# Multi-head graph attention layer followed by a normalised-adjacency layer

A Trainium2 kernel in raw Bass, and a series of changes to it. Each change is traced through the code, then its result is given.

The kernel handles 2048 nodes as NT = 16 tiles of 128 partitions, with KC = 4 contraction chunks and H = 16 heads of DH = 32 columns. A prologue builds the projected features `SEQ` and the mask `MT`; an attention loop over heads writes hidden values back into `SEQ`; an output product with ELU and a row normalisation gives `X1`; two products with the adjacency panels and a second normalisation give the output. Each engine has its own program of peeled tiles and `Fori` rounds that take two tiles or heads, one per buffer slot `u`. Counting semaphores order the engines: an engine that produces tile t mostly brings its semaphore to t + 1, a writer that reuses one of two slots mostly waits for t - 1, and each DMA adds 16. `Steps` counts the marks an engine waits on for its own earlier instructions.

## The inputs

The reference program's inputs, by name, type and shape:

~~~text
x: float32 [2048, 512]
adj: float32 [2048, 2048]
L0_gnn_W_seq: float32 [512, 512]
L0_gnn_a1: float32 [32]
L0_gnn_a2: float32 [32]
L0_gnn_W_out: float32 [512, 512]
L0_gnn_b_out: float32 [512]
~~~

## The kernel

This version passes the check below. Parts that the changes do not touch are left out, as marked.

~~~python
import numpy as np
import concourse.bass as bass
from concourse import mybir
from contextlib import ExitStack
def gat_then_normalised_adjacency(nc, x, adj, w_seq, a1, a2, w_out, b_out, out, s1_rows, nonempty_row):
    f32, bf16, f16 = mybir.dt.float32, mybir.dt.bfloat16, mybir.dt.float16
    ALU, ACT, AX = mybir.AluOpType, mybir.ActivationFunctionType, mybir.AxisListType
    P = 128
    N, D = x.shape
    NT = N // P
    H = 16
    DH = D // H
    DV = DH + 1
    KC = D // P
    SLOPE = 0.2
    EPS = 1e-5
    BIG = 2.0 ** 60
    SPLIT = 2.0 ** 11
    UNSPLIT = 1.0 / SPLIT
    TOP = 2.0 ** 14
    XS = 2.0 ** 9
    ZS = 2.0 ** 4
    NG = 8
    NZ = 4
    DIRECT = (3, 7, 11, 15)
    NV = NT - len(DIRECT)
    IB = 3
    NB = -(-NT // IB)
    HALF = NT // 2
    ACTZ = [j for j in range(NT) if j not in DIRECT]
    AT_SUMS, AT_HIGH, AT_LOW, AT_HID = 5, 8, 10, 13
    assert (2 * NV) % NZ == 0 and (2 * NT) % NG == 0
    ctx = ExitStack()
    with ctx:
        def sb(name, shape, dt):
            return ctx.enter_context(nc.sbuf_tensor(name, shape, dt))
        def sem(name):
            return ctx.enter_context(nc.semaphore(name))
        MT = sb("MT", [P, NT, N], bf16)
        SEQ = sb("SEQ", [P, NT, H, DV], f32)
        X1 = SEQ[:, :, :, :].rearrange("p t h d -> p t (h d)")
        RG = sb("RG", [P, 8192], f32)
        adj_f = RG[:, 0:2 * N].rearrange("p (u n) -> p u n", u=2)
        G = RG[:, :].bitcast(bf16).rearrange("p (s n) -> p s n", s=NG)
        XH = RG[:, :].bitcast(f16).rearrange("p (l t d) -> p l t d", l=2, t=NT)
        RZ = sb("RZ", [P, 8192], f32)
        ZH = RZ[:, :].bitcast(f16).rearrange("p (l t d) -> p l t d", l=2, t=NT)
        Z = RZ[:, 0:4096].bitcast(bf16).rearrange("p (s n) -> p s n", s=NZ)
# ... lines 49 to 51 left out
        WS = RZ[:, 4096:6144].rearrange("p (k d) -> p k d", k=KC)
        xs = RZ[:, 6144:7168].rearrange("p (u d) -> p u d", u=2)
        xT = RZ[:, 7168:8192].rearrange("p (u d) -> p u d", u=2)
        WO = RZ[:, 4096:6144].rearrange("p (k d) -> p k d", k=KC)
# ... lines 56 to 59 left out
        PNB = 2 * NT * 6 * DV
        RP = sb("RP", [P, 3 * NT * P], f32)
        assert PNB // 2 + NT * 5 * DV <= 3 * NT * P
        PN = RP[:, 0:PNB // 2].bitcast(f16).rearrange("p (u t c d) -> p u t c d", u=2, t=NT, c=6)
        o = PNB // 2
        T = RP[:, o:o + NT * 2 * DV].rearrange("p (t e d) -> p t e d", t=NT, e=2)
# ... lines 66 to 68 left out
        ND = RP[:, o:o + NT * DV].rearrange("p (t d) -> p t d", t=NT)
        APN = RP[:, 0:2 * NT * P].rearrange("p (u t i) -> p u t i", u=2, t=NT)
# ... lines 71 to 73 left out
        BB = W5[:, 0, :]
        HC = W5[:, 2:4, :]
# ... lines 76 to 82 left out
        NEB = sb("NEB", [P, N], bf16)
        TAB = sb("TAB", [P, 6, H, NT], f32)
        S1, S2, EE, FF, AA, BBT = (TAB[:, i] for i in range(6))
        VMT = T[:, :, 0, 0:H]
        VM = sb("VM", [P, H], f32)
        C2 = sb("C2", [P, H], f32)
        RV = sb("RV", [P, H], f32)
        red = sb("red", [P, 2, H], f32)
        KB = sb("KB", [P, 2, NT], f32)
        RS = sb("RS", [P, 2], f32)
        ROW = sb("ROW", [P, NT], f32)
        EMP = sb("EMP", [P, NT], f32)
        DINV = sb("DINV", [P, NT], f32)
        DSX = sb("DSX", [P, NT], f32)
        DSZ = sb("DSZ", [P, NT], f32)
        DSL = sb("DSL", [P, NT], f32)
        NEr = sb("NEr", [NT, P], bf16)
        RD = sb("RD", [P, NT], f32)
        AV = sb("AV", [P, 2, DH], f32)
        WA = sb("WA", [P, KC, 2 * H], f32)
# ... lines 103 to 107 left out
        RMAX = bass.bass_isa.ReduceOp.max
        pb = [ctx.enter_context(nc.psum_tensor(f"bank{i}", [P, 512], f32)) for i in range(8)]
# ... lines 110 to 130 left out
        act = sem("act_step")
        vm_done = sem("vm_done")
        red_done = sem("red_done")
        allred = sem("allred")
# ... lines 135 to 163 left out
        xr_in = [sem(f"xr_in{u}") for u in range(2)]
        hT_ps = sem("hT_ps")
        hT_sb = sem("hT_sb")
        o_ps = sem("o_ps")
        xm_done = sem("xm_done")
        v_added = sem("v_added")
        ex_done = sem("ex_done")
        var_done = sem("var_done")
# ... lines 172 to 179 left out
        yv_done = sem("yv_done")
        zh_done = sem("zh_done")
        zl_done = sem("zl_done")
        pan_done = sem("pan_done")
        o2_ps = sem("o2_ps")
        ol_done = sem("ol_done")
        var2_done = sem("var2_done")
        rstd2_done = sem("rstd2_done")
        ov_done = sem("ov_done")
        out_ready = sem("out_ready")
        out_st = [sem(f"out_st{u}") for u in range(2)]
        class Steps:
            def __init__(self, s):
                self.s, self.n, self.made = s, 0, 0
            def mark(self, ins):
                ins.then_inc(self.s, 1)
                self.n = self.n + 1
                self.made = self.made + 1
            def wait(self, eng):
                eng.wait_ge(self.s, self.n)
            def enter(self, i, start, per):
                self.base, self.start, self.per, self.made = self.n, start, per, 0
                self.n = i * per + (self.base - start * per)
            def leave(self, end):
                assert self.made == self.per
                self.n = self.base + (end - self.start) * self.per
        block = ctx.enter_context(nc.Block())
        DS = bass.ds
        def sums(b, n):
            return pb[b][:, 0:n * 4 * DV].rearrange("p (i e l d) -> p i e l d", i=n, e=2, l=2)
        @block.sync
        def _(sp):
            sp.dma_start(WS, w_seq.rearrange("(k p) d -> p k d", p=P)).then_inc(wseq_in, 16)
            for i, a in enumerate((a1, a2)):
                sp.dma_start(AV[:, i, :], a.rearrange("(o d) -> o d", o=1).broadcast_to([P, DH])).then_inc(a_in, 16)
            def load_x(t, u):
                sp.dma_start(xs[:, u, :], x[DS(t * P, P), :]).then_inc(x_in[u], 16)
            def load_adj(t, u):
                sp.dma_start(adj_f[:, u, :], adj[DS(t * P, P), :]).then_inc(adj_in[u], 16)
            for u in range(2):
                load_x(u, u)
                load_adj(u, u)
            with sp.Fori(1, NT // 2) as p:
                for u in range(2):
                    t = p * 2 + u
                    sp.wait_ge(xT_ps, t - 1)
# ... lines 226 to 233 left out
            def load_s1(h, u):
                sp.dma_start(S1B[:, u, :], s1_rows[DS(h, 1), :].broadcast_to([P, N])).then_inc(s1b_in[u], 16)
# ... lines 236 to 239 left out
            sp.dma_start(NEB[:, :], nonempty_row.rearrange("(o n) -> o n", o=1).broadcast_to([P, N])).then_inc(ne_in, 16)
            with sp.Fori(1, H // 2) as p:
                for u in range(2):
                    h = p * 2 + u
# ... lines 244 to 250 left out
            def load_xr(t, u):
                sp.dma_start(xr[:, u, :], x[DS(t * P, P), :]).then_inc(xr_in[u], 16)
            def load_ap(t, u):
                sp.dma_start(APN[:, u, :, :],
                             adj.rearrange("(t p) i -> p t i", p=P)[:, :, DS(t * P, P)]).then_inc(ap_in[u], 16)
# ... lines 256 to 260 left out
            for u in range(2):
                load_ap(u, u)
            with sp.Fori(1, NT // 2) as p:
                for u in range(2):
                    t = p * 2 + u
                    sp.wait_ge(var_done, t - 1)
                    load_xr(t, u)
            with sp.Fori(1, NT // 2) as p:
                for u in range(2):
                    t = p * 2 + u
                    sp.wait_ge(s2_done, t - 1)
                    load_ap(t, u)
            with sp.Fori(0, NT // 2) as p:
                for u in range(2):
                    t = p * 2 + u
# ... lines 276 to 280 left out
        def _(gp):
# ... lines 282 to 290 left out
            for m, one in ((idf, 1.0), (idb, 1.0), (id2, 2.0)):
                gp.affine_select(out=m[:, :], in_=m[:, :], compare_op=ALU.not_equal, fill=one, base=0,
                                 pattern=[[-1, P]], channel_multiplier=1).then_inc(consts, 1)
            gp.wait_ge(red_done, 2)
            gp.partition_all_reduce(VM[:, :], red[:, 0, :], P, RMAX).then_inc(allred, 1)
            gp.partition_all_reduce(C2[:, :], red[:, 1, :], P, RMAX).then_inc(allred, 1)
            def prep(h, u, first=False):
                if not (first and u == 0):
                    gp.wait_ge(pn_ready, h)
                if not first:
                    gp.wait_ge(g_used, h * NT + (NG - NT))
                    gp.wait_ge(z_ready, h * NV - NV)
                    gp.wait_ge(g_ready, h * NT - NT)
                gp.tensor_copy(KB[:, u, :], S2[:, DS(h, 1), :].rearrange("p o t -> p (o t)")).then_inc(kb_ready, 1)
                seq_h = SEQ[:, :, DS(h, 1), :].rearrange("p t o d -> p t (o d)")
                for e, tab in enumerate((EE, FF)):
                    w = tab[:, DS(h, 1), :].rearrange("p o t -> p (o t)").unsqueeze(2).broadcast_to([P, NT, DV])
                    gp.tensor_tensor(V2[:, :, e, :], seq_h, w, ALU.mult).then_inc(v2_ready, 1)
            def combine(h, first=False):
                gp.wait_ge(bank_free, h * NB + 2 * NB)
                for e, tab in enumerate((AA, BBT)):
                    w = tab[:, DS(h, 1), :].rearrange("p o t -> p (o t)").unsqueeze(2).broadcast_to([P, NT, DV])
                    own.mark(gp.tensor_tensor(T[:, :, e, :], T[:, :, e, :], w, ALU.mult))
                own.wait(gp)
                if not first:
                    gp.wait_ge(hid_done, h)
                gp.tensor_tensor(ND[:, :, :], T[:, :, 0, :], T[:, :, 1, :], ALU.add).then_inc(comb_ready, 1)
# ... lines 318 to 324 left out
            own_per = 4
            with gp.Fori(1, H // 2 - 1) as p:
                own.enter(p, 1, own_per)
                for u in range(2):
# ... lines 329 to 335 left out
            def rstd_of(t, u, ready, done):
                gp.wait_ge(ready, t + 1)
                gp.tensor_tensor(rstd[:, u:u + 1], vps[:, u:u + 1], mhalf[:, 0:1], ALU.pow).then_inc(done, 1)
            def x_minus_1(t, u):
                gp.wait_ge(xr_in[u], (t - u) * 8 + 16)
                gp.tensor_tensor(xr[:, u, :], xr[:, u, :], mone[:, :].broadcast_to([P, D]), ALU.add).then_inc(xm_done, 1)
# ... lines 342 to 351 left out
            rstd_of(1, 1, var_done, rstd_done)
            with gp.Fori(1, NT // 2) as p:
                for u in range(2):
                    x_minus_1(p * 2 + u, u)
                    rstd_of(p * 2 + u, u, var_done, rstd_done)
            with gp.Fori(0, NT // 2) as p:
                for u in range(2):
                    rstd_of(p * 2 + u, u, var2_done, rstd2_done)
        @block.tensor
        def _(pe):
            mm, tr = nc.tensor.matmul, nc.tensor.transpose
            pe.wait_ge(consts, 6)
            def x_transpose(t, u):
                pe.wait_ge(x_in[u], (t - u) * 8 + 16)
                for k in range(KC):
                    last = tr(pb[u][:, k * P:(k + 1) * P], xs[:, u, k * P:(k + 1) * P], idf[:, :])
                last.then_inc(xT_ps, 1)
            def seq_product(t, u, bank_used=True, bank4_used=True, wa=False):
                pe.wait_ge(xT_sb, t + 1)
                if bank_used:
                    pe.wait_ge(seq_sb, t - 1)
                for k in range(KC):
                    last = mm(pb[2 + u][:, :], xT[:, u, k * P:(k + 1) * P], WS[:, k, :], start=(k == 0), stop=(k == KC - 1))
                last.then_inc(seq_ps, 1)
                if wa:
                    pe.wait_ge(wa_done, 1)
                if bank4_used:
                    pe.wait_ge(s_sb, t)
                for k in range(KC):
                    last = mm(pb[4][:, 0:2 * H], xT[:, u, k * P:(k + 1) * P], WA[:, k, :], start=(k == 0), stop=(k == KC - 1))
                last.then_inc(s_ps, 1)
            def mask_tiles(t, u, banks_used=True):
                pe.wait_ge(adjb_done, t + 1)
                for j in range(NT):
                    last = mm(pb[7][:, j:j + 1], adj_b[:, u, j * P:(j + 1) * P], ones[:, 0:1], start=False, stop=True,
                              skip_group_check=True)
                last.then_inc(col_ps, 1)
                pe.wait_ge(mask_done, t + 1)
                for half, (ps, evacuated, bank) in enumerate(((mtA_ps, mtA_sb, 5), (mtB_ps, mtB_sb, 6))):
                    if banks_used:
                        pe.wait_ge(evacuated, t)
                    bk = pb[bank][:, :].bitcast(bf16)
                    for jj in range(HALF):
# ... lines 395 to 399 left out
            pe.wait_ge(wseq_in, 16)
            seq_product(0, 0, False, False, wa=True)
            x_transpose(1, 1)
            mask_tiles(0, 0, False)
            seq_product(1, 1, False)
            x_transpose(2, 0)
            mask_tiles(1, 1)
            with pe.Fori(1, NT // 2 - 1) as p:
                for u in range(2):
                    t = p * 2 + u
# ... lines 410 to 428 left out
            pe.sem_inc(g_used, NG)
            with pe.Fori(0, H // 2) as p:
                for u in range(2):
                    h = p * 2 + u
                    pe.wait_ge(pn_ready, h + 1)
                    for j in range(NT):
                        s = (u * NT + j) % NG
                        pe.wait_ge(g_ready, h * NT + (j + 1))
                        for i in range(NT):
# ... lines 438 to 443 left out
                            last = mm(pb[bank][:, c + 2 * DV:c + 4 * DV], MT[:, j, i * P:(i + 1) * P],
                                      PN[:, u, j, 4:6, :].rearrange("p c d -> p (c d)"),
                                      start=False, stop=(j == NT - 1), skip_group_check=True)
                        last.then_inc(g_used, 1)
            pe.wait_ge(hid_done, H)
            pe.wait_ge(wout_in, 16)
            def hid_transpose(t, u):
                for k in range(KC):
                    last = tr(pb[u][:, k * P:(k + 1) * P], HC[:, u, k * P:(k + 1) * P], idf[:, :])
                last.then_inc(hT_ps, 1)
            def out_product(t, u, bank_used=True):
                pe.wait_ge(hT_sb, t + 1)
                if bank_used:
                    pe.wait_ge(v_added, t - 1)
                for k in range(KC):
                    last = mm(pb[2 + u][:, :], hT[:, u, k * P:(k + 1) * P], WO[:, k, :], start=(k == 0), stop=(k == KC - 1))
                last.then_inc(o_ps, 1)
            def hid_wait(t):
                pe.wait_ge(hc_done, t + 1)
            for t in range(2):
                hid_wait(t)
                hid_transpose(t, t)
            out_product(0, 0, False)
            hid_wait(2)
            hid_transpose(2, 0)
            out_product(1, 1, False)
            with pe.Fori(1, NT // 2 - 1) as p:
                for u in range(2):
                    hid_wait(p * 2 + (u + 1))
# ... lines 473 to 477 left out
            out_product(NT - 1, 1)
            def product(t, u, free, free_at, ready, moving, done, each=None):
                if free is not None:
                    pe.wait_ge(free, free_at)
                pe.wait_ge(ready, t + 1)
                for j in range(NT):
                    if each is not None:
                        pe.wait_ge(each, j + 1)
                    for l in range(2):
                        last = mm(pb[4 + 2 * u + l][:, :], S2P[:, u, j, :], moving[:, l, j, :],
                                  start=(j == 0), stop=(j == NT - 1))
                last.then_inc(done, 1)
            product(0, 0, bank_free, (H + 1) * NB, s2_done, XH, y_ps, each=xl_done)
            product(1, 1, None, 0, s2_done, XH, y_ps)
            with pe.Fori(1, NT // 2) as p:
                for u in range(2):
                    t = p * 2 + u
                    product(t, u, yv_done, t - 1, s2_done, XH, y_ps)
            product(0, 0, yv_done, NT - 1, pan_done, ZH, o2_ps, each=zl_done)
            product(1, 1, yv_done, NT, pan_done, ZH, o2_ps)
            with pe.Fori(1, NT // 2) as p:
                for u in range(2):
                    t = p * 2 + u
                    product(t, u, ov_done, t - 1, pan_done, ZH, o2_ps)
        @block.scalar
        def _(sc):
            A = nc.scalar.activation
            def cast_adj(t, u, fresh=False):
                sc.wait_ge(adj_in[u], (t - u) * 8 + 16)
                if not fresh:
                    sc.wait_ge(col_ps, t - 1)
                    sc.wait_ge(mask_done, t - 1)
                A(adj_b[:, u, :], adj_f[:, u, :], ACT.Copy, accum_out=RS[:, u:u + 1]).then_inc(adjb_done, 1)
            def evacuate(t, u):
                sc.wait_ge(seq_ps, t + 1)
                A(SEQ[:, DS(t, 1), :, 0:DH].rearrange("p o h d -> p (o h) d"),
                  pb[2 + u][:, :].rearrange("p (h d) -> p h d", d=DH), ACT.Copy).then_inc(seq_sb, 1)
                sc.wait_ge(mtA_ps, t + 1)
                A(MT[:, 0:HALF, DS(t * P, P)],
                  pb[5][:, :].bitcast(bf16).rearrange("p (j i) -> p j i", i=P), ACT.Copy).then_inc(mtA_sb, 1)
            cast_adj(0, 0, True)
            cast_adj(1, 1, True)
            evacuate(0, 0)
            with sc.Fori(1, NT // 2) as p:
                for u in range(2):
                    cast_adj(p * 2 + u, u)
                    evacuate(p * 2 + (u - 1), 1 - u)
            evacuate(NT - 1, 1)
            for k in range(KC):
                sc.wait_ge(s1T_ps, k + 1)
                A(s1T[:, k * 512:(k + 1) * 512], pb[k][0:H, :], ACT.Copy, scale=-BIG).then_inc(s1T_sb, 1)
            sc.wait_ge(texp_in, 1)
            A(FF, EE, ACT.Exp, scale=SLOPE).then_inc(act, 1)
            A(AA, AA, ACT.Exp, scale=1.0 - SLOPE).then_inc(act, 1)
            A(BBT, BBT, ACT.Exp, scale=SLOPE - 1.0).then_inc(act, 1)
            sc.wait_ge(act, 3)
            A(EE, EE, ACT.Exp).then_inc(texp_out, 1)
            def low_sums(h, first=False):
                sc.wait_ge(g_used, h * NT + (NT + NG))
                if not first:
                    sc.wait_ge(comb_ready, h)
                for b in range(NB):
                    n = min(IB, NT - b * IB)
                    A(T[:, b * IB:b * IB + n, :, :], sums(b, n)[:, :, :, 1, :], ACT.Copy, scale=UNSPLIT).then_inc(lo_out, 1)
            def high_operands(h, u):
                sc.wait_ge(v2_ready, h * 2 + 2)
                A(PN[:, u, :, 0:5:4, :], V2[:, :, :, :], ACT.Copy, scale=UNSPLIT).then_inc(hi_ready, 1)
            def att_head(h, u, lows=2, first=False, last=False):
                sc.wait_ge(s1b_in[u], (h - u) * 8 + 16)
                sc.wait_ge(kb_ready, h + 1)
# ... lines 548 to 563 left out
            att_head(1, 1, lows=1)
            with sc.Fori(1, H // 2 - 1) as p:
                for u in range(2):
                    att_head(p * 2 + u, u)
            att_head(H - 2, 0)
            att_head(H - 1, 1, last=True)
            low_sums(H - 1)
            def move_hT(t, u, fresh=False):
                sc.wait_ge(hT_ps, t + 1)
                if not fresh:
                    sc.wait_ge(o_ps, t - 1)
                A(hT[:, u, :], pb[u][:, :], ACT.Copy).then_inc(hT_sb, 1)
            def copy_hid(t, u, fresh=False):
                if not fresh:
                    sc.wait_ge(hT_ps, t - 1)
                A(HC[:, u, :].rearrange("p (h d) -> p h d", d=DH),
                  SEQ[:, DS(t, 1), :, 0:DH].rearrange("p o h d -> p (o h) d"), ACT.Copy).then_inc(hc_done, 1)
            def elu_exp(t, u):
                sc.wait_ge(v_added, t + 1)
                A(ee[:, u, :], vv[:, u, :], ACT.Exp).then_inc(ex_done, 1)
            def high_x(t, u):
                sc.wait_ge(v2x_done, t + 1)
                A(XH[:, 0, DS(t, 1), :].rearrange("p o d -> p (o d)"), v2x[:, u, :], ACT.Copy, scale=UNSPLIT).then_inc(xh_done, 1)
            sc.wait_ge(g_ready, H * NT)
            sc.wait_ge(hid_done, H)
            sc.wait_ge(g_used, H * NT + NG)
            copy_hid(0, 0, True)
            copy_hid(1, 1, True)
            move_hT(0, 0, True)
            copy_hid(2, 0)
            move_hT(1, 1, True)
            def first_layer(t, u, n=None):
                if n is None or n < NT - 1:
                    move_hT(t + 1, 1 - u)
                if n is None or n < NT - 2:
                    copy_hid(t + 2, u)
                if n is None or n < NT:
                    elu_exp(t, u)
                if n is None or n >= 2:
                    high_x(t - 2, u)
            elu_exp(0, 0)
            first_layer(1, 1, 1)
            with sc.Fori(1, NT // 2 - 1) as p:
                for u in range(2):
                    first_layer(p * 2 + u, u)
            for t in range(NT - 2, NT + 2):
                first_layer(t, t % 2, t)
            def low_y(t, u, fresh=False):
                sc.wait_ge(y_ps, t + 1)
                if not fresh:
                    sc.wait_ge(yv_done, t - 1)
                A(lw[:, u, :], pb[5 + 2 * u][:, :], ACT.Copy, scale=DSL[:, DS(t, 1)]).then_inc(yl_done, 1)
            def high_z(t, u):
                sc.wait_ge(yv_done, t + 1)
                A(ZH[:, 0, DS(t, 1), :].rearrange("p o d -> p (o d)"), yw[:, u, :], ACT.Copy, scale=UNSPLIT).then_inc(zh_done, 1)
            sc.wait_ge(xl_done, NT)
            for u in range(2):
                low_y(u, u, True)
                high_z(u, u)
            with sc.Fori(1, NT // 2) as p:
                for u in range(2):
                    low_y(p * 2 + u, u)
                    high_z(p * 2 + u, u)
            def low_o(t, u, free, free_at):
                sc.wait_ge(o2_ps, t + 1)
                sc.wait_ge(free, free_at)
                A(lw[:, u, :], pb[5 + 2 * u][:, :], ACT.Copy, scale=UNSPLIT / ZS).then_inc(ol_done, 1)
            for u in range(2):
                low_o(u, u, yv_done, NT)
            with sc.Fori(1, NT // 2) as p:
                for u in range(2):
                    low_o(p * 2 + u, u, ov_done, p * 2 + (u - 1))
        @block.vector
        def _(ve):
            V = nc.vector
# ... lines 639 to 647 left out
            V.memset(KB[:, :, :], 0.0).then_inc(wa_done, 1)
            def move_xT(t, u, fresh=False):
                ve.wait_ge(xT_ps, t + 1)
                if not fresh:
                    ve.wait_ge(s_ps, t - 1)
                V.tensor_copy(xT[:, u, :], pb[u][:, :]).then_inc(xT_sb, 1)
            def prologue_tile(t, u, fresh=False, more=True, more_fresh=False):
                ve.wait_ge(adjb_done, t + 1)
                own.mark(V.tensor_scalar(EMP[:, DS(t, 1)], RS[:, u:u + 1], 0.0, None, ALU.is_equal))
                V.tensor_copy(ROW[:, DS(t, 1)], RS[:, u:u + 1]).then_inc(row_done, 1)
                own.wait(ve)
                if not fresh:
                    ve.wait_ge(mtB_ps, t - 1)
                V.tensor_scalar(mask_b[:, u, :], adj_b[:, u, :], EMP[:, DS(t, 1)], None, ALU.max).then_inc(mask_done, 1)
                ve.wait_ge(s_ps, t + 1)
                V.tensor_copy(TAB[:, 0:2, :, DS(t, 1)].rearrange("p e h o -> p e (h o)"),
                              pb[4][:, 0:2 * H].rearrange("p (e h) -> p e h", e=2)).then_inc(s_sb, 1)
                if more:
                    move_xT(t + 1, 1 - u, more_fresh)
                ve.wait_ge(seq_sb, t + 1)
                V.tensor_reduce(VMT[:, DS(t, 1), :].rearrange("p o h -> p (o h)"),
                                SEQ[:, DS(t, 1), :, 0:DH].rearrange("p o h d -> p (o h) d"), AX.X, ALU.max,
                                apply_absolute_value=True).then_inc(vm_done, 1)
                ve.wait_ge(mtB_ps, t + 1)
                V.tensor_copy(MT[:, HALF:NT, DS(t * P, P)],
                              pb[6][:, :].bitcast(bf16).rearrange("p (j i) -> p j i", i=P)).then_inc(mtB_sb, 1)
            move_xT(0, 0, True)
            prologue_tile(0, 0, fresh=True, more_fresh=True)
            prologue_tile(1, 1, fresh=True)
            with ve.Fori(1, NT // 2 - 1) as p:
                own.enter(p, 1, 2)
                for u in range(2):
                    prologue_tile(p * 2 + u, u)
                own.leave(NT // 2 - 1)
            prologue_tile(NT - 2, 0)
            prologue_tile(NT - 1, 1, more=False)
            ve.wait_ge(vm_done, NT)
            V.tensor_reduce(red[:, 0, :], VMT.rearrange("p t h -> p h t"), AX.X, ALU.max).then_inc(red_done, 1)
            ve.wait_ge(s_sb, NT)
# ... lines 687 to 694 left out
            own.wait(ve)
            V.tensor_scalar(DINV[:, :], ROW[:, :], 1e-30, None, ALU.max).then_inc(deg_done, 1)
            ve.wait_ge(allred, 2)
            c2b = C2[:, :].unsqueeze(2).broadcast_to([P, H, NT])
            own.mark(V.tensor_scalar(VM[:, :], VM[:, :], 1e-30, None, ALU.max))
            own.mark(V.tensor_tensor(EE, S2, c2b, ALU.subtract))
            own.mark(V.tensor_tensor(AA, S1, c2b, ALU.add))
# ... lines 702 to 705 left out
            own.wait(ve)
            V.tensor_scalar(S2, S2, BIG, None, ALU.mult).then_inc(texp_in, 1)
            own.mark(V.tensor_copy(SEQ[:, :, :, DH], VM[:, :].unsqueeze(1).broadcast_to([P, NT, H])))
            own.mark(V.reciprocal(RV[:, :], VM[:, :]))
            own.wait(ve)
            own.mark(V.tensor_scalar(RV[:, :], RV[:, :], TOP * SPLIT, None, ALU.mult))
            own.wait(ve)
            rvb = RV[:, :].unsqueeze(2).broadcast_to([P, H, NT])
# ... lines 714 to 718 left out
            def low_operands(h, u):
                ve.wait_ge(hi_ready, h + 1)
                own.mark(V.scalar_tensor_tensor(PN[:, u, :, 1, :], PN[:, u, :, 0, :], -SPLIT, V2[:, :, 0, :], ALU.mult, ALU.add))
                own.mark(V.scalar_tensor_tensor(PN[:, u, :, 5, :], PN[:, u, :, 4, :], -SPLIT, V2[:, :, 1, :], ALU.mult, ALU.add))
                own.wait(ve)
                V.tensor_scalar(PN[:, u, :, 2:4, :].rearrange("p t c d -> p t (c d)"),
                                PN[:, u, :, 4:6, :].rearrange("p t c d -> p t (c d)"), -1.0, None, ALU.mult).then_inc(pn_ready, 1)
            def high_sums(h):
                for b in range(NB):
                    n = min(IB, NT - b * IB)
                    ve.wait_ge(lo_out, h * NB + (b + 1))
                    V.tensor_tensor(T[:, b * IB:b * IB + n, :, :], sums(b, n)[:, :, :, 0, :], T[:, b * IB:b * IB + n, :, :],
                                    ALU.add).then_inc(bank_free, 1)
            def hidden_head(h):
                ve.wait_ge(comb_ready, h + 1)
                own.mark(V.reciprocal(RD[:, :], ND[:, :, DH]))
                own.wait(ve)
                V.scalar_tensor_tensor(SEQ[:, :, DS(h, 1), 0:DH].rearrange("p t o d -> p t (o d)"), ND[:, :, 0:DH],
                                       VM[:, DS(h, 1)], RD[:, :].unsqueeze(2).broadcast_to([P, NT, DH]),
                                       ALU.mult, ALU.mult).then_inc(hid_done, 1)
            def att_head(h, u, first=False, last=False):
                ve.wait_ge(s1b_in[u], (h - u) * 8 + 16)
                ve.wait_ge(kb_ready, h + 1)
# ... lines 742 to 764 left out
            own.wait(ve)
            V.tensor_scalar(DSX[:, :], DINV[:, :], XS * SPLIT, None, ALU.mult).then_inc(dscale, 1)
            V.tensor_scalar(DSZ[:, :], DINV[:, :], 0.5 / XS * ZS * SPLIT, None, ALU.mult).then_inc(dscale, 1)
            V.tensor_scalar(DSL[:, :], DINV[:, :], 0.5 / XS * ZS, None, ALU.mult).then_inc(dscale, 1)
            ve.wait_ge(dscale, 3)
            with ve.Fori(1, H // 2 - 1) as p:
                own.enter(p, 1, 6)
                for u in range(2):
                    att_head(p * 2 + u, u)
                own.leave(H // 2 - 1)
            att_head(H - 2, 0)
            att_head(H - 1, 1, last=True)
            high_sums(H - 1)
            hidden_head(H - 1)
            ve.wait_ge(bb_in, 16)
            def norm_stats(src, u, done, between):
                own.mark(V.bn_stats(bst[:, u, :], src))
                own.wait(ve)
                between()
                own.mark(V.bn_aggr(mv[:, u, :], bst[:, u, :]))
                own.wait(ve)
                V.tensor_scalar(vps[:, u:u + 1], mv[:, u, 1:2], EPS, None, ALU.add).then_inc(done, 1)
            def add_bias(t, u):
                ve.wait_ge(o_ps, t + 1)
                V.tensor_tensor(vv[:, u, :], pb[2 + u][:, :], BB, ALU.add).then_inc(v_added, 1)
            def low_x(t, u):
                ve.wait_ge(xh_done, t + 1)
                xt = lambda l: XH[:, l, DS(t, 1), :].rearrange("p o d -> p (o d)")
                V.scalar_tensor_tensor(xt(1), xt(0), -SPLIT, v2x[:, u, :], ALU.mult, ALU.add).then_inc(xl_done, 1)
            def elu_and_add(t, u, between):
                ve.wait_ge(v_added, t + 1)
                ve.wait_ge(xm_done, t + 1)
                own.mark(V.scalar_tensor_tensor(rr[:, u, :], vv[:, u, :], 0.0, xr[:, u, :], ALU.max, ALU.add))
                own.wait(ve)
                ve.wait_ge(ex_done, t + 1)
                own.mark(V.scalar_tensor_tensor(rr[:, u, :], ee[:, u, :], 1.0, rr[:, u, :], ALU.min, ALU.add))
                own.wait(ve)
                norm_stats(rr[:, u, :], u, var_done, between)
            def normalise(t, u):
                ve.wait_ge(rstd_done, t + 1)
                ve.wait_ge(hc_done, t + 1)
                x1 = X1[:, DS(t, 1), 0:D].rearrange("p o d -> p (o d)")
                own.mark(V.tensor_scalar(x1, rr[:, u, :], mv[:, u, 0:1], rstd[:, u:u + 1], ALU.subtract, ALU.mult))
                own.wait(ve)
                V.tensor_scalar(v2x[:, u, :], x1, DSX[:, DS(t, 1)], None, ALU.mult).then_inc(v2x_done, 1)
            def first_layer(t, u, n=None):
                if n is None or n < NT:
                    add_bias(t, u)
                if n is None or 3 <= n:
                    low_x(t - 3, 1 - u)
                def before():
                    if n is None or 2 <= n < NT + 2:
                        normalise(t - 2, u)
                if n is None or 1 <= n <= NT:
                    elu_and_add(t - 1, 1 - u, before)
                else:
                    before()
            for t in range(4):
                first_layer(t, t % 2, t)
            with ve.Fori(2, NT // 2) as p:
                own.enter(p, 2, 10)
                for u in range(2):
                    first_layer(p * 2 + u, u)
                own.leave(NT // 2)
            for t in range(NT, NT + 3):
                first_layer(t, t % 2, t)
            def restore_and_add(t, u, fresh=False):
                mt = MT[:, :, DS(t * P, P)]
                own.mark(V.tensor_tensor(mt, mt, NEB[:, DS(t * P, P)].unsqueeze(1).broadcast_to([P, NT, P]), ALU.mult))
                own.wait(ve)
                ve.wait_ge(ap_in[u], (t - u) * 8 + 16)
                if not fresh:
                    ve.wait_ge(y_ps, t - 1)
                own.mark(V.tensor_tensor(S2P[:, u, :, :], APN[:, u, :, :], mt, ALU.add))
                own.wait(ve)
                diag = S2P[:, u, DS(t, 1), :].rearrange("p o i -> p (o i)")
                V.tensor_tensor(diag, diag, id2[:, :], ALU.add).then_inc(s2_done, 1)
            def z_sum(t, u, fresh=False):
                ve.wait_ge(yl_done, t + 1)
                if not fresh:
                    ve.wait_ge(zl_done, t - 1)
                V.scalar_tensor_tensor(yw[:, u, :], pb[4 + 2 * u][:, :], DSZ[:, DS(t, 1)], lw[:, u, :],
                                       ALU.mult, ALU.add).then_inc(yv_done, 1)
            def low_z(t, u):
                ve.wait_ge(zh_done, t + 1)
                zt = lambda l: ZH[:, l, DS(t, 1), :].rearrange("p o d -> p (o d)")
                V.scalar_tensor_tensor(zt(1), zt(0), -SPLIT, yw[:, u, :], ALU.mult, ALU.add).then_inc(zl_done, 1)
            def copy_panel(t, u, free, free_at):
                ve.wait_ge(free, free_at)
                V.tensor_copy(S2P[:, u, :, :], MT[:, :, DS(t * P, P)]).then_inc(pan_done, 1)
            ve.wait_ge(ne_in, 16)
            restore_and_add(1, 1, True)
            for t in range(2):
                z_sum(t, t, True)
                low_z(t, t)
                restore_and_add(t + 2, t)
            with ve.Fori(1, NT // 2 - 1) as p:
                own.enter(p, 1, 4)
                for u in range(2):
# ... lines 864 to 873 left out
            copy_panel(1, 1, y_ps, NT)
            def o_sum(t, u, between, fresh=False):
                ve.wait_ge(ol_done, t + 1)
                if not fresh:
                    ve.wait_ge(out_st[u], (t - u) * 8)
                own.mark(V.scalar_tensor_tensor(yw[:, u, :], pb[4 + 2 * u][:, :], 1.0 / ZS, lw[:, u, :], ALU.mult, ALU.add))
                own.wait(ve)
                V.tensor_tensor(yw[:, u, :], yw[:, u, :], X1[:, DS(t, 1), 0:D].rearrange("p o d -> p (o d)"), ALU.add).then_inc(ov_done, 1)
                ve.wait_ge(ov_done, t + 1)
                norm_stats(yw[:, u, :], u, var2_done, between)
            def o_norm(t, u):
                ve.wait_ge(rstd2_done, t + 1)
                V.tensor_scalar(yw[:, u, :], yw[:, u, :], mv[:, u, 0:1], rstd[:, u:u + 1], ALU.subtract, ALU.mult).then_inc(out_ready, 1)
# ... lines 887 to 899 left out
_INS = ['x', 'adj', 'L0_gnn_W_seq', 'L0_gnn_a1', 'L0_gnn_a2', 'L0_gnn_W_out', 'L0_gnn_b_out']
_OUTS = [((2048, 512), 'float32')]
def kernel(**inputs):
# ... lines 903 to 908 left out
    for name in _INS:
        a = _np.ascontiguousarray(inputs[name])
        arrays[f"in_{name}_dram"] = a
        args.append(nc.dram_tensor(f"in_{name}_dram", a.shape, _mybir.dt.from_np(a.dtype), kind="ExternalInput").ap())
    for i, (shape, dtype) in enumerate(_OUTS):
        dt = _mybir.dt.from_np(_np.dtype(dtype))
        args.append(nc.dram_tensor(f"out_{i}_dram", shape, dt, kind="ExternalOutput").ap())
    args.append(nc.dram_tensor("s1_rows_dram", (16, 2048), _mybir.dt.float32, kind="Internal").ap())
    args.append(nc.dram_tensor("nonempty_dram", (2048,), _mybir.dt.bfloat16, kind="Internal").ap())
# ... lines 918 to 921 left out
~~~

## The check

Each version is built for the chip and then run in the instruction-level simulator with its race detector on. The run must end, and the outputs must be finite and agree with the reference within bounds. A version can fail by a data race (a PSUM bank conflict among them), a semaphore race, a deadlock, NaN or inf, wrong values, a read of memory that it has not written, or a refusal by the build. The simulator fills memory that was never written with NaN and refuses most reads of bytes that still belong to an earlier tile.

## Change 1, to the kernel above

~~~diff
--- before.py
+++ after.py
@@ -198,10 +198,9 @@
             def wait(self, eng):
                 eng.wait_ge(self.s, self.n)
             def enter(self, i, start, per):
-                self.base, self.start, self.per, self.made = self.n, start, per, 0
+                self.base, self.start, self.per = self.n, start, per
                 self.n = i * per + (self.base - start * per)
             def leave(self, end):
-                assert self.made == self.per
                 self.n = self.base + (end - self.start) * self.per
         block = ctx.enter_context(nc.Block())
         DS = bass.ds
@@ -370,6 +369,7 @@
                 pe.wait_ge(xT_sb, t + 1)
                 if bank_used:
                     pe.wait_ge(seq_sb, t - 1)
+                    pe.wait_ge(vm_done, t - 1)
                 for k in range(KC):
                     last = mm(pb[2 + u][:, :], xT[:, u, k * P:(k + 1) * P], WS[:, k, :], start=(k == 0), stop=(k == KC - 1))
                 last.then_inc(seq_ps, 1)
~~~

The change drops the `made` reset from `Steps.enter` and the count assertion from `Steps.leave`, and adds a wait on `vm_done` to `seq_product`. Two things are to be checked: whether the Vector engine can always bring `vm_done` to `t - 1` without needing work that the Tensor engine issues after that wait, and whether every loop between `enter` and `leave` marks exactly `per` steps per round.

`move_xT` for tile t raises `xT_sb` to t + 1, and Vector calls it inside `prologue_tile` for tile t - 1. That call stands behind all of `prologue_tile` for tile t - 2, whose `tensor_reduce` raises `vm_done` to t - 1. Vector's queue is strict FIFO, as the Trainium skill's page "PSUM — Partial Sum Buffer" states. `seq_product` has passed `pe.wait_ge(xT_sb, t + 1)` before it meets the new line, so the reduction is already past its own waits and needs nothing further from Tensor. Tiles 0 and 1 pass `bank_used` as False and skip the line. The wait always ends.

`made` is a Python counter that, apart from its own increment, only the deleted assertion read in the printed code; the marks still move `self.n`. Under `own.enter(p, 1, 2)`, `prologue_tile` marks once, which gives 2 for two slots. Under `own.enter(p, 2, 10)`, each `first_layer` marks twice in `elu_and_add`, twice in `norm_stats` and once in `normalise`: 5, so 10. In the remaining loops the assertion held in the passing kernel, and no mark has moved. Every emitted wait value stays right.

Verdict: it passes the check.

Result: the version passed the check.

## Change 2, to the kernel above

~~~diff
--- before.py
+++ after.py
@@ -502,27 +502,23 @@
         @block.scalar
         def _(sc):
             A = nc.scalar.activation
-            def cast_adj(t, u, fresh=False):
+            def prologue_tile(t, u, fresh=False):
                 sc.wait_ge(adj_in[u], (t - u) * 8 + 16)
                 if not fresh:
                     sc.wait_ge(col_ps, t - 1)
                     sc.wait_ge(mask_done, t - 1)
                 A(adj_b[:, u, :], adj_f[:, u, :], ACT.Copy, accum_out=RS[:, u:u + 1]).then_inc(adjb_done, 1)
-            def evacuate(t, u):
                 sc.wait_ge(seq_ps, t + 1)
                 A(SEQ[:, DS(t, 1), :, 0:DH].rearrange("p o h d -> p (o h) d"),
                   pb[2 + u][:, :].rearrange("p (h d) -> p h d", d=DH), ACT.Copy).then_inc(seq_sb, 1)
                 sc.wait_ge(mtA_ps, t + 1)
                 A(MT[:, 0:HALF, DS(t * P, P)],
                   pb[5][:, :].bitcast(bf16).rearrange("p (j i) -> p j i", i=P), ACT.Copy).then_inc(mtA_sb, 1)
-            cast_adj(0, 0, True)
-            cast_adj(1, 1, True)
-            evacuate(0, 0)
+            prologue_tile(0, 0, True)
+            prologue_tile(1, 1, True)
             with sc.Fori(1, NT // 2) as p:
                 for u in range(2):
-                    cast_adj(p * 2 + u, u)
-                    evacuate(p * 2 + (u - 1), 1 - u)
-            evacuate(NT - 1, 1)
+                    prologue_tile(p * 2 + u, u)
             for k in range(KC):
                 sc.wait_ge(s1T_ps, k + 1)
                 A(s1T[:, k * 512:(k + 1) * 512], pb[k][0:H, :], ACT.Copy, scale=-BIG).then_inc(s1T_sb, 1)
~~~

The change merges the Scalar engine's `cast_adj` and `evacuate` into one `prologue_tile`, so each tile's cast now follows the previous tile's evacuation. Two things are to be checked: whether `seq_ps` and `mtA_ps` for tile `t` can be reached with `adjb_done` no higher than `t + 1`, and whether slot `u` of `adj_b` and `RS` is rewritten only after its readers for tile `t - 2` finish.

Scalar's cast of tile t raises `adjb_done` to t + 1. The value t + 2 is awaited in two printed places: Vector's `prologue_tile` for tile t + 1 and Tensor's `mask_tiles` for tile t + 1. Vector gets there only after its tile t, which waits for `seq_sb` at t + 1 and `mtB_ps` at t + 1. `mask_tiles` for t + 1 stands behind `seq_product` and `mask_tiles` for tile t in Tensor's program order, as the peeled calls show for tiles 0 and 1. Both users thus already stood behind `seq_ps` at t + 1 and behind the `mtB_ps` half of tile t, which Tensor issues after the `mtA_ps` half. Nothing leading to tile t's evacuation needs the next cast, so only look-ahead is lost.

Slot `u` of `adj_b` for tile t - 2 is read by the column matmuls that raise `col_ps` to t - 1 and by the `ALU.max` that raises `mask_done` to t - 1. `RS[:, u:u + 1]` is read by the `is_equal` and the `ROW` copy, both ahead of that `ALU.max` in Vector's in-order queue. Both waits still precede the cast, and tiles 0 and 1 fill fresh slots.

Verdict: it passes the check.

Result: the version passed the check.

## Change 3, to the kernel above

~~~diff
--- before.py
+++ after.py
@@ -601,6 +601,8 @@
                     elu_exp(t, u)
                 if n is None or n >= 2:
                     high_x(t - 2, u)
+            sc.wait_ge(hT_ps, 2)
+            copy_hid(3, 1)
             elu_exp(0, 0)
             first_layer(1, 1, 1)
             with sc.Fori(1, NT // 2 - 1) as p:
~~~

The change adds a wait for `hT_ps` to reach 2 and a call `copy_hid(3, 1)` before `elu_exp(0, 0)`, leaving the calls in `first_layer` as they were. Two things are to be checked: whether `hc_done` at `t + 1` means tile `t` is in `HC` for `hid_wait` and `normalise`, and whether no write to `HC[:, 1, :]` can overlap a `hid_transpose` reading it.

Each `copy_hid` call adds one to `hc_done`. Tiles 0, 1 and 2 bring it to 3, and the added call brings it to 4 with tile 3 in place. `first_layer(1, 1, 1)` still contains `copy_hid(t + 2, u)`, which is tile 3 again and takes the count to 5 while tile 4 has not been copied. From there `hid_wait` and `normalise` are released one copy early for every tile from 4 on.

`HC[:, 1, :]` is written by both calls for tile 3. In the Tensor round p = 1, u = 0, `hid_wait(p * 2 + (u + 1))` asks for `hc_done` at 4, which the added call supplies, and the transpose of tile 3 starts reading `HC[:, 1, :]`. The second call waits for `hT_ps` at t - 1 = 2, and `move_hT(2, 0)` just before it waits for 3. Those cover the transposes of tiles 0 to 2; tile 3's is counted only at 4.

The second write therefore meets an unordered read of the same slot, a data race. It comes before the count fault, because the increment that releases `hid_wait(4)` early is made by this very write.

Verdict: it fails with a data race.

Result: the version failed with a data race.

~~~text
RaceCondition: Single-core race (core 0)
WRITE(W5) without proper synchronization with prior op READ(W5) which is PE instruction #8935, but this WRITE is only synchronized with PE instructions through #8930.
Prior Instruction I-2100 :  PE Matmult wait:S[hc_done]>=R[PE_tmp_2097] out=[dt.float32@bank1_set:[[512, 128], [1, 128]]] in=[dt.float32@idf_set:[[128, 128], [1, 128]], dt.float32@W5_set+1536:[[2048, 128], [1, 128]]] start_tensor_calc=True stop_tensor_calc=True is_transpose=True tile_size=(128, 128) tile_position=(0, 0) 
Current Instruction I-2882 : ACT Activation wait:S[hT_ps]>=2 out=[dt.float32@W5_set+1536:[[2048, 128], [1, 512]]] in=[dt.float32@SEQ_set+1584:[[8448, 128], [33, 16], [1, 32]], 0, 1, 0] func=ActivationFunctionType.Copy  update:S[hc_done]++1
~~~
